# A change to a kernel

A Trainium2 kernel in raw Bass. Each change is traced through the code before it is run; then its result is given, and at the end why.

## The inputs

The reference program's inputs, by name, type and shape:

~~~text
L0_attn_x: float32 [1, 1024, 256]
L0_attn_wq: float32 [256, 2048]
L0_attn_w_down: float32 [256, 128]
L0_attn_w_up: float32 [128, 4096]
L0_attn_wo: float32 [2048, 256]
L0_ffn_router_w: float32 [64, 256]
L0_ffn_w1: float32 [64, 96, 256]
L0_ffn_v1: float32 [64, 96, 256]
L0_ffn_w2: float32 [64, 96, 256]
L0_c: float32 [1, 256]
L0_wmod: float32 [256, 1536]
L1_attn_ln_gamma: float32 [256]
L1_attn_ln_beta: float32 [256]
L1_attn_expand: float32 [1088, 256]
L1_attn_project: float32 [256, 512]
L1_attn_pos_mult: float32 []
L1_ffn_gate_w: float32 [8, 256]
L1_ffn_expert_wg: float32 [8, 352, 256]
L1_ffn_expert_wd: float32 [8, 256, 176]
L1_ffn_shared_wg: float32 [704, 256]
L1_ffn_shared_wd: float32 [256, 352]
L1_c: float32 [1, 256]
L1_wmod: float32 [256, 1536]
~~~

## The kernel

This version passes the check below. Parts that the changes do not touch are left out, as marked.

~~~python
from contextlib import ExitStack
import concourse.bass as bass
from concourse import mybir
F32 = mybir.dt.float32
F32R = mybir.dt.float32r
BF16 = mybir.dt.bfloat16
ALU = mybir.AluOpType
ACT = mybir.ActivationFunctionType
AX = mybir.AxisListType.X
P = 128
T = 1024
NT = T // P
D = 256
KD = D // P
H = 16
DH = 128
LAG = 7
QLAG = 3
# ... lines 19 to 31 left out
def wait_pos(eng, sem, count):
    if not isinstance(count, int) or count > 0:
        eng.wait_ge(sem, count)
def finish_modulation(dve, m, gneg, gsign, step):
    dve.tensor_scalar(m[:, :, 1, :], m[:, :, 1, :], 1.0, None, ALU.add).then_inc(step, 1)
    dve.tensor_scalar(gneg[:], m[:, :, 2, :], -1.0, 0.25, ALU.mult, ALU.max).then_inc(step, 1)
    dve.tensor_scalar(gsign[:], m[:, :, 2, :], 0.0, 2.0, ALU.is_ge, ALU.mult).then_inc(step, 1)
    dve.wait_ge(step, 3)
    dve.tensor_tensor(gneg[:], gneg[:], m[:, :, 2, :], ALU.max).then_inc(step, 1)
    dve.wait_ge(step, 4)
    dve.scalar_tensor_tensor(m[:, :, 2, :], gsign[:], -1.0, gneg[:], ALU.add, ALU.mult).then_inc(step, 1)
def modulation(nc, src, cst, late, modv, s_col, x_res, load_sem, norm_sems, stats, mv):
    with ExitStack() as ctx:
        c_col = ctx.enter_context(nc.sbuf_tensor("c_col", [P, 2, KD], F32))
        s_wide = ctx.enter_context(nc.sbuf_tensor("s_wide", [P, KD, P], F32))
        wmod = ctx.enter_context(nc.sbuf_tensor("wmod", [P, KD, 6 * D], F32))
        gneg = ctx.enter_context(nc.sbuf_tensor("gneg", [P, 2, D], F32))
        gsign = ctx.enter_context(nc.sbuf_tensor("gsign", [P, 2, D], F32))
        ps = [ctx.enter_context(nc.psum_tensor(f"mod_ps{i}", [P, 512], F32)) for i in range(3)]
        c_loaded, wmod_loaded, const_loaded = (nc.alloc_semaphore(n) for n in ("c_loaded", "wmod_loaded", "const_loaded"))
        silu_done, wide_done, mod_ready, mod_copied, gate_step = (
            nc.alloc_semaphore(n) for n in ("silu_done", "wide_done", "mod_ready", "mod_copied", "gate_step"))
        with nc.Block() as block:
            @block.sync
            def _(sp):
# ... lines 57 to 59 left out
                sp.dma_start(wmod[:], src["L0_wmod"].rearrange("(k p) n -> p k n", p=P)).then_inc(wmod_loaded, 16)
                sp.dma_start(x_res[:], src["L0_attn_x"].rearrange("o (n p) d -> p (o n) d", p=P)).then_inc(load_sem, 16)
                for dst, name in cst:
                    sp.dma_start(dst, src[name]).then_inc(const_loaded, 16)
                for dst, name, loaded in late:
                    sp.dma_start(dst, src[name]).then_inc(loaded, 16)
# ... lines 66 to 68 left out
            def _(act):
                act.wait_ge(c_loaded, 32)
                act.activation(s_col[:], c_col[:], ACT.Silu).then_inc(silu_done, 1)
            @block.tensor
            def _(pe):
                pe.wait_ge(wmod_loaded, 16)
                pe.wait_ge(wide_done, KD)
                for n in range(3):
                    for k in range(KD):
                        mm = pe.matmul(ps[n][:], s_wide[:, k, :], wmod[:, k, n * 512:(n + 1) * 512], start=(k == 0), stop=(k == KD - 1))
                    mm.then_inc(mod_ready, 1)
            @block.vector
            def _(dve):
                dve.wait_ge(silu_done, 1)
                for k in range(KD):
                    dve.tensor_copy(s_wide[:, k, :], s_col[:, 0, k:k + 1].to_broadcast([P, P])).then_inc(wide_done, 1)
                dve.wait_ge(load_sem, 16)
                for t in range(NT):
# ... lines 87 to 95 stand in the diff
            nc.alloc_semaphore("ln_" + n) for n in ("stats", "mv", "std", "rstd", "z", "h", "turned", "copied", "copied_k1", "cols"))
        self.norms = self.turns = self.folded = 0
def tile_stats(dve, sems, norm, x_t, stats, mv, t):
    dve.bn_stats(stats[:, t, :], x_t).then_inc(sems.stats, 1)
    dve.wait_ge(sems.stats, norm * NT + t + 1)
    dve.bn_aggr(mv[:, t, :], stats[:, t, :]).then_inc(sems.mv, 1)
def norm_tiles(nc, tag, sems, x, scale, shift, h, mv, eps_col, hT=None, ident=None, loads=None, next_stats=None):
    with ExitStack() as ctx:
# ... lines 104 to 106 left out
        ps = [ctx.enter_context(nc.psum_tensor(f"{tag}_ps{i}", [P, 512], F32)) for i in range(4)]
        norms, turns = sems.norms, sems.turns
        with nc.Block() as block:
# ... lines 110 to 114 left out
            def _(dve):
                for t in range(NT):
                    dve.scalar_tensor_tensor(z[:, t, :], x[:, t, :], mv[:, t, 0:1], scale, ALU.subtract, ALU.mult).then_inc(sems.z, 1)
# ... lines 118 to 121 left out
                for t in range(NT):
                    dve.wait_ge(sems.z, (norms - sems.folded) * NT + t + 1)
                    dve.scalar_tensor_tensor(h[:, t, :], z[:, t, :], rstd[:, t:t + 1], shift, ALU.mult, ALU.add).then_inc(sems.h, 1)
# ... lines 125 to 128 left out
            def _(act):
                act.activation(std[:], mv[:, :, 1], ACT.Sqrt, bias=eps_col[:]).then_inc(sems.std, 1)
# ... lines 131 to 147 left out
def norm_turned(nc, tag, sems, x, scale, shift, hT, mv, ident, eps_col, loads=None):
    with ExitStack() as ctx:
# ... lines 150 to 152 left out
        cols = ctx.enter_context(nc.sbuf_tensor(f"{tag}_cols", [P, 2, KD], F32))
        ps = [[ctx.enter_context(nc.psum_tensor(f"{tag}_ps{k}{i}", [P, 512], F32)) for i in range(2)] for k in range(KD)]
# ... lines 155 to 204 left out
def latent(nc, hT, ckvT, ckv, w_down, ident):
    with ExitStack() as ctx:
        ps = [ctx.enter_context(nc.psum_tensor(f"lat_ps{i}", [P, 512], F32)) for i in range(4)]
        lat_ready, lat_copied, turned, ckv_copied = (nc.alloc_semaphore("lat_" + n) for n in ("ready", "copied", "turned", "ckv_copied"))
        with nc.Block() as block:
            @block.tensor
            def _(pe):
# ... lines 212 to 215 left out
                for c in range(2):
# ... lines 217 to 219 left out
                    mm.then_inc(turned, 1)
            @block.vector
            def _(dve):
                for c in range(2):
                    dve.wait_ge(lat_ready, c + 1)
                    dve.tensor_copy(ckvT[:, c * 512:(c + 1) * 512], ps[c][:]).then_inc(lat_copied, 1)
            @block.scalar
            def _(act):
                for c in range(2):
                    act.wait_ge(turned, c + 1)
                    act.activation(ckv[:, 4 * c:4 * c + 4, :], ps[2 + c][:].rearrange("p (n l) -> p n l", n=4), ACT.Copy).then_inc(ckv_copied, 1)
def attention0(nc, src, hT, ckvT, ckv, outT, wv_t, wo, late_loaded, rope, rope_loaded, ident, ident_b, mask_b):
    with ExitStack() as ctx:
        def sb(name, shape, dt=F32):
# ... lines 234 to 249 stand in the diff
        sems = []
        def sem(n):
# ... lines 252 to 259 stand in the diff
        t_copied = [sem("t_copied0"), sem("t_copied1")]
        pv_done, o_copied, pool_steps = sem("pv_done"), sem("o_copied"), sem("pool_steps")
        wov_ready, wov_copied = sem("wov_ready"), sem("wov_copied")
        wq_d = src["wq_split"].rearrange("(k p) n -> p k n", p=P)
        wk_d = src["w_k"]
        def scores_view(slot, i):
            w = (i + 1) * P
            if w <= 512:
                return s_ps[slot][:, 0:1, 0:w], [(0, 0, w)]
            return s_ps[slot][:, 0:2, 0:w // 2], [(0, 0, w // 2), (1, w // 2, w)]
        def steps(eng, step):
# ... lines 271 to 276 left out
            for i in range(NT):
                step(H - 1, i, (H - 1) % 2)
            for i in range(3):
                step(H, i, H % 2)
        def at(h, i, u):
            if i < 0:
                h, i, u = h - 1, i + NT, 1 - u
            if i >= NT:
                h, i, u = h + 1, i - NT, 1 - u
# ... lines 286 to 298 stand in the diff
                    for b in range(2):
# ... lines 300 to 330 stand in the diff
                        for bank, lo, hi in parts:
                            top = max(hi, 2 * P)
                            for m, (q, k) in enumerate(((qk_hi, qk_hi), (qk_hi, qk_lo), (qk_lo, qk_hi))):
                                mm = pe.matmul(s_ps[i % 2][:, bank, 0:top - lo], q[u][:, 0, i * P:(i + 1) * P], k[u][:, 1, lo:top],
                                               start=(m == 0), stop=(m == 2 and hi < (i + 1) * P), skip_group_check=True)
# ... lines 336 to 341 stand in the diff
                            before = g - 2 if j == 0 else hp * 4 + tp - 4
                            wait_pos(pe, t_copied[j], before)
                            for kb in range(4 * j, min(4 * j + 4, tp + 1)):
                                mm = pe.transpose(t_ps[j][:, (kb % 4) * P:(kb % 4 + 1) * P],
                                                  probs[tp % 4][:, kb * P:(kb + 1) * P], ident[:])
                            mm.then_inc(t_ready[j], 1)
# ... lines 348 to 368 stand in the diff
                        pe.wait_ge(wov_copied, n - 3)
                    for v in range(2):
                        mm = pe.matmul(s_ps[n // 2 % 2][:, n % 2, v * D:(v + 1) * D], wv_t[:, 2 * n + v, :], wo[:, 2 * n + v, :],
                                       start=(v == 0), stop=True, skip_group_check=True)
                    mm.then_inc(wov_ready, 1)
                pe.wait_ge(wov_copied, H // 2)
# ... lines 375 to 393 stand in the diff
                    if real(h1):
                        dve.wait_ge(exp_done, g)
                        dve.reciprocal(rinv[:, t1 % 4:t1 % 4 + 1], rowsum[:, t1 % 4:t1 % 4 + 1]).then_inc(recip_done, 1)
                    if real(h):
                        dve.wait_ge(s_ready, g + 1)
                        dve.tensor_reduce(nmax[:, i % 4:i % 4 + 1], scores_view(i % 2, i)[0], mybir.AxisListType.XY, ALU.max,
                                          negate=True).then_inc(max_done, 1)
                    if real(hp) and tp >= 4:
                        dve.wait_ge(t_ready[1], hp * 4 + tp - 3)
                        wait_pos(dve, pv_done, g - 3)
                        w = tp - 3
                        dve.tensor_copy(probsT[tp % 2][:, 4:4 + w, :], t_ps[1][:, 0:w * P].rearrange("p (a c) -> p a c", a=w))\
                           .then_inc(t_copied[1], 1)
# ... lines 407 to 432 stand in the diff
                        w = min(tp + 1, 4)
                        act.activation(probsT[tp % 2][:, 0:w, :], t_ps[0][:, 0:w * P].rearrange("p (a c) -> p a c", a=w),
                                       ACT.Copy).then_inc(t_copied[0], 1)
                    if real(h):
                        act.wait_ge(max_done, g + 1)
                        view, parts = scores_view(i % 2, i)
# ... lines 439 to 479 stand in the diff
    with ExitStack() as ctx:
        wo_hi, wo_lo = (ctx.enter_context(nc.sbuf_tensor(f"wo_{n}", [P, H, D], F32R)) for n in ("hi", "lo"))
        o_hi, o_lo = ([ctx.enter_context(nc.sbuf_tensor(f"o_{n}{i}", [P, H, P], F32R)) for i in range(2)] for n in ("hi", "lo"))
        part = [ctx.enter_context(nc.sbuf_tensor(f"wo_part{i}", [P, D], F32)) for i in range(2)]
        ps = [ctx.enter_context(nc.psum_tensor(f"wo_ps{i}", [P, 512], F32)) for i in range(2)]
        y_ready, gated, added, hi_done, lo_done = (nc.alloc_semaphore("wo_" + n) for n in ("ready", "gated", "added", "hi_done", "lo_done"))
        def tile(t):
            return outT[:, :, t * P:(t + 1) * P]
        with nc.Block() as block:
# ... lines 489 to 492 left out
            def _(act):
                act.activation(wo_hi[:], wo[:], ACT.Copy).then_inc(hi_done, 1)
                for t in range(1, NT):
                    if t >= 3:
                        act.wait_ge(y_ready, t - 1)
                    act.activation(o_hi[t % 2][:], tile(t), ACT.Copy).then_inc(hi_done, 1)
# ... lines 499 to 533 left out
def route0(nc, loaded, rw, ones_b, before_b, tok_id, wmod, s_col, mod1, hT, h_stored, info, place, posT, ident):
    with ExitStack() as ctx:
        def sb(name, shape, dt=F32):
            return ctx.enter_context(nc.sbuf_tensor(name, shape, dt))
        def sem(n):
            return nc.alloc_semaphore("r0_" + n)
        s_wide = sb("s_wide1", [P, KD, P])
        mod_ps = [ctx.enter_context(nc.psum_tensor(f"mod1_ps{i}", [P, 512], F32)) for i in range(3)]
# ... lines 542 to 547 left out
        ps = [ctx.enter_context(nc.psum_tensor(f"r_ps{i}", [P, 512], F32)) for i in range(4)]
# ... lines 549 to 636 left out
class ExpertLoads0:
    RING = 4
    def __init__(self, nc, ctx, src, ident):
        def sb(name, shape, dt=F32):
            return ctx.enter_context(nc.sbuf_tensor(name, shape, dt))
        self.src, self.ident = src, ident
# ... lines 643 to 645 left out
        self.slot_c, self.own = sb("slot_c", [P, C0]), sb("e_own", [P, 3 * EPB])
        self.w_ready = [nc.alloc_semaphore(f"e0_w_ready{i}") for i in range(self.RING)]
        self.const_ready, self.y_ready = nc.alloc_semaphore("e0_const_ready"), nc.alloc_semaphore("e0_y_ready")
# ... lines 649 to 655 left out
def experts0(nc, src, load, norm_sems, stats, mv, h_rows, place, info, slot_c, own, posT, mod1, gate, x_res):
    with ExitStack() as ctx:
        def sb(name, shape, dt=F32):
            return ctx.enter_context(nc.sbuf_tensor(name, shape, dt))
        def sem(n):
            return nc.alloc_semaphore("e0_" + n)
        w_up, w_dn, sel, c_col = load.w_up, load.w_dn, load.sel, load.c_col
        w_ready, const_ready, y_ready = load.w_ready, load.const_ready, load.y_ready
# ... lines 664 to 675 left out
        gneg, gsign = sb("gneg1", [P, 2, D]), sb("gsign1", [P, 2, D])
# ... lines 677 to 688 left out
        def real(b):
            return 0 <= b < NSB
# ... lines 691 to 693 left out
        with nc.Block() as block:
# ... lines 695 to 699 left out
            def _(pe):
# ... lines 701 to 705 left out
                for b in STEPS:
# ... lines 707 to 741 left out
                    if real(b - 3):
                        pe.wait_ge(lo_done, b - 2)
                        pe.wait_ge(back_done, 2 * b - 4)
                        for t in range(NT):
                            for y in (y_hi, y_lo):
                                mm = pe.matmul(sum_ps[:, t // 2, t % 2, :], back[(b - 3) % 4][:, t * P:(t + 1) * P], y[(b - 3) % 2][:],
                                               start=(b == 3 and t % 2 == 0 and y is y_hi), stop=(b == NSB + 2 and y is y_lo),
                                               skip_group_check=True)
# ... lines 750 to 833 left out
def project1(nc, w_loaded, pos_loaded, w, pm, hT, qT, kT, value, catT, bias, mask_b):
    VAL, PRE = EXP1 - D, EXP1
    with ExitStack() as ctx:
        def sb(name, shape, dt=F32):
            return ctx.enter_context(nc.sbuf_tensor(name, shape, dt))
        def sem(n):
            return nc.alloc_semaphore("p1_" + n)
# ... lines 841 to 843 left out
        ps = [ctx.enter_context(nc.psum_tensor(f"p1_ps{i}", [P, 512], F32)) for i in range(8)]
        h_hi, h_lo = sb("h2_hi", [P, KD, T], F32R), sb("h2_lo", [P, KD, T], F32R)
        w_hi, w_lo = sb("expand_hi", [P, KD, 2 * EXP1], F32R), sb("expand_lo", [P, KD, 2 * EXP1], F32R)
        w_v = w[:, :, 6 * QK1:]
        pos_abs, pos_ln, pos_step = (sem(n) for n in ("pos_abs", "pos_ln", "pos_step"))
        hi_done, lo_done, qk_hi = (sem(n) for n in ("hi_done", "lo_done", "qk_hi"))
        qk_ready, qk_copied, v_ready, v_gate, v_done, l_ready, l_gate, l_done = (
            sem(n) for n in ("qk_ready", "qk_copied", "v_ready", "v_gate", "v_done", "l_ready", "l_gate", "l_done"))
# ... lines 852 to 941 left out
def attend1(nc, src, weights, norm_sems, stats, mv, qT, kT, value, catT, bias, hm, gate, x_res, ident):
    with ExitStack() as ctx:
        def sb(name, shape, dt=F32):
            return ctx.enter_context(nc.sbuf_tensor(name, shape, dt))
        def sem(n):
            return nc.alloc_semaphore("a1_" + n)
        proj = sb("proj1", [P, 4, D])
        s_sb = [sb(f"s1_{i}", [P, T]) for i in range(2)]
        probs = [sb(f"probs1_{i}", [P, T]) for i in range(3)]
        probsT = [sb(f"probs1T{i}", [P, NT, P]) for i in range(2)]
# ... lines 952 to 955 left out
        o_ps = ctx.enter_context(nc.psum_tensor("o1_ps", [P, 512], F32))
        y_ps = ctx.enter_context(nc.psum_tensor("y1_ps", [P, 512], F32))
        w_loaded, s_ready, biased, max_done, exp_done, recip_done, norm_done, pv_done, o_copied, y_ready, y_step, added = (
# ... lines 959 to 962 left out
        parts = [[(0, 0, (i + 1) * P)] if i < 4 else [(0, 0, (i + 1) * P // 2), (1, (i + 1) * P // 2, (i + 1) * P)] for i in range(NT)]
# ... lines 964 to 1068 left out
def route1(nc, loaded, rw, hT, combT_hi, combT_lo, h_hi, h_lo, ident):
    with ExitStack() as ctx:
        def sb(name, shape, dt=F32):
            return ctx.enter_context(nc.sbuf_tensor(name, shape, dt))
# ... lines 1073 to 1078 left out
        ps = ctx.enter_context(nc.psum_tensor("r1_ps", [P, 512], F32))
        turn_ps = [ctx.enter_context(nc.psum_tensor(f"r1_turn_ps{i}", [P, 512], F32)) for i in range(2)]
        logits_ready, shifted_done, exp_done, step_done, split_done, comb_done, comb_turned, comb_hi, comb_lo = (
            nc.alloc_semaphore("r1_" + n) for n in ("logits_ready", "shifted_done", "exp_done", "step_done", "split_done", "comb_done", "comb_turned", "comb_hi", "comb_lo"))
# ... lines 1083 to 1086 left out
        with nc.Block() as block:
# ... lines 1088 to 1115 left out
            def _(dve):
# ... lines 1117 to 1148 left out
                for j in range(2):
                    dve.wait_ge(comb_hi, j + 1)
                    cols = slice(j * 512, (j + 1) * 512)
                    dve.tensor_tensor(combT_lo[0:NE1, cols], turn_ps[j][0:NE1, :], combT_hi[0:NE1, cols], ALU.subtract).then_inc(comb_lo, 1)
class ExpertWeights1:
    def __init__(self, nc, ctx, src):
        def sb(name, shape, dt=F32):
            return [ctx.enter_context(nc.sbuf_tensor(f"{name}{i}", shape, dt)) for i in range(2)]
        self.src = src
# ... lines 1158 to 1160 left out
        self.ready = [nc.alloc_semaphore(f"w1_ready{i}") for i in range(2)]
        self.up_hi, self.up_split, self.dn_split = (nc.alloc_semaphore("w1_" + n) for n in ("up_hi", "up_split", "dn_split"))
    def load(self, sp, c, b):
# ... lines 1164 to 1171 left out
def experts1(nc, weights, h_hi, h_lo, combT_hi, combT_lo, gate, x_res, out):
    with ExitStack() as ctx:
        def sb(name, shape, dt=F32):
            return ctx.enter_context(nc.sbuf_tensor(name, shape, dt))
        def sem(n):
            return nc.alloc_semaphore("e1_" + n)
        UNITS, W = 2, T // 2
        wd, wu_hi, wu_lo, wd_hi, wd_lo = weights.wd, weights.wu_hi, weights.wu_lo, weights.wd_hi, weights.wd_lo
        w_ready, up_split, dn_split = weights.ready, weights.up_split, weights.dn_split
# ... lines 1181 to 1198 left out
        def real(c):
            return not isinstance(c, int) or 0 <= c < NC1
        with nc.Block() as block:
# ... lines 1202 to 1232 left out
            def _(pe):
                def product(out, b, g, toks):
                    for k in range(KD):
                        cols = slice((2 * k + g) * P, (2 * k + g + 1) * P)
# ... lines 1237 to 1239 left out
                def step(c, b):
                    if real(c):
                        pe.wait_ge(up_split, c + 1)
                        for q in range(UNITS):
                            toks = slice(q * W, (q + 1) * W)
                            unit = UNITS * c + q
# ... lines 1246 to 1253 left out
                    if real(c - 1):
                        first, last = isinstance(c, int) and c == 1, isinstance(c, int) and c == NC1
# ... lines 1256 to 1265 left out
            def _(act):
                def step(c, b):
                    if not real(c):
                        return
                    for q in range(UNITS + 1):
# ... lines 1271 to 1275 left out
                        if q >= 1:
                            act.wait_ge(act_done, n)
                            wait_pos(act, dn_done, c - 1)
                            act.activation(a_hi[b][:, (q - 1) * W:q * W], act_w[(q - 1) % 2][:], ACT.Copy).then_inc(hi_done, 1)
                steps(act, step)
            @block.vector
            def _(dve):
                def step(c, b):
                    if not real(c):
                        return
                    for q in range(UNITS + 1):
                        n = UNITS * c + q
                        if q < UNITS:
# ... lines 1289 to 1291 left out
                            dve.tensor_tensor(glu[q % 2][:], sil[q % 2][:], bank(b, q, 1)[:], ALU.mult).then_inc(glu_done, 1)
                        if q >= 1:
                            cols = slice((q - 1) * W, q * W)
                            dve.wait_ge(hi_done, n)
                            dve.tensor_tensor(a_lo[b][:, cols], act_w[(q - 1) % 2][:], a_hi[b][:, cols], ALU.subtract).then_inc(lo_done, 1)
                        if q < UNITS:
# ... lines 1298 to 1300 left out
                            dve.tensor_tensor(act_w[q % 2][:], glu[q % 2][:], bank(b, q, 2)[:], ALU.mult).then_inc(act_done, 1)
                steps(dve, step)
                dve.wait_ge(dn_done, NC1)
                for q in range(NT // 2):
                    dve.tensor_tensor(part[:, q], sum_ps[:, q], gate.unsqueeze(1).to_broadcast([P, 2, D]), ALU.mult).then_inc(gated, 1)
                dve.wait_ge(gated, NT // 2)
                for q in range(2, NT // 2):
                    x = x_res[:, 2 * q:2 * q + 2, :]
                    dve.tensor_tensor(x, x, part[:, q], ALU.add).then_inc(added_late, 1)
def rest(nc, src, norm_sems, stats, mv, x_res, row, modv, s_col, ident, mask_b, eps_col, out, stop):
    with ExitStack() as ctx:
        def sb(name, shape, dt=F32):
            return ctx.enter_context(nc.sbuf_tensor(name, shape, dt))
        posT = sb("posT", [P, T], BF16)
        place, info = sb("place", [P, NT, E0]), sb("info", [P, NT, NSB, INFO], BF16)
        load = ExpertLoads0(nc, ctx, src, ident)
        h_rows = nc.dram_tensor("h1_rows", (T, D), F32).ap()
        with ExitStack() as routing:
            h = routing.enter_context(nc.sbuf_tensor("h1", [P, NT, D], F32))
            hT = routing.enter_context(nc.sbuf_tensor("h1T", [P, KD, T], F32))
            rw = routing.enter_context(nc.sbuf_tensor("rw", [P, KD, E0], F32))
            ones_b, before_b = (routing.enter_context(nc.sbuf_tensor(n, [P, P], BF16)) for n in ("ones_b", "before_b"))
            tok_id = routing.enter_context(nc.sbuf_tensor("tok_id", [P, NT, 2], BF16))
            wmod = routing.enter_context(nc.sbuf_tensor("wmod1", [P, KD, 6 * D], F32))
            loaded, h_stored = nc.alloc_semaphore("r0_loaded"), nc.alloc_semaphore("r0_h_stored")
            norms = norm_sems.norms
            def loads(sp):
                for dst, name in ((rw, "router_t"), (ones_b, "ones_b"), (before_b, "before_b"), (tok_id, "tok_id"), (wmod, "wmod1_p")):
                    sp.dma_start(dst[:], src[name]).then_inc(loaded, 16)
                load.constants(sp)
                for t in range(NT):
                    sp.wait_ge(norm_sems.h, norms * NT + t + 1)
                    sp.dma_start(h_rows[t * P:(t + 1) * P, :], h[:, t, :]).then_inc(h_stored, 16)
# ... lines 1334 to 1341 stand in the diff
        def sb(name, shape, dt=F32):
            return ctx.enter_context(nc.sbuf_tensor(name, shape, dt))
        weights = ExpertWeights1(nc, ctx, src)
        layer1(nc, src, norm_sems, stats, mv, x_res, row, ident, mask_b, eps_col, weights)
        if stop < 4:
            return
        h_hi, h_lo = sb("h3_hi", [P, KD, T], F32R), sb("h3_lo", [P, KD, T], F32R)
        combT_hi, combT_lo = sb("combT_hi", [P, T], F32R), sb("combT_lo", [P, T], F32R)
        rw = sb("rw1", [P, KD, E1])
        with nc.sbuf_tensor("h3T", [P, KD, T], F32) as hT:
            rw_loaded = nc.alloc_semaphore("r1_loaded")
            norm_turned(nc, "ln4", norm_sems, x_res, row(1, 4), row(1, 3), hT, mv, ident, eps_col,
                        lambda sp: sp.dma_start(rw[:], src["gate_t"]).then_inc(rw_loaded, 16))
            route1(nc, rw_loaded, rw, hT, combT_hi, combT_lo, h_hi, h_lo, ident)
        experts1(nc, weights, h_hi, h_lo, combT_hi, combT_lo, row(1, 5), x_res, out)
def layer1(nc, src, norm_sems, stats, mv, x_res, row, ident, mask_b, eps_col, weights):
    with ExitStack() as ctx:
        def sb(name, shape, dt=F32):
            return ctx.enter_context(nc.sbuf_tensor(name, shape, dt))
        rows = sb("ln_rows", [P, 2, D])
        hm, hT, mv2 = sb("hm", [P, NT, D]), sb("h2T", [P, KD, T]), sb("mv2", [P, NT, 2])
# ... lines 1363 to 1365 left out
        rows_loaded, w_loaded, pos_loaded = (nc.alloc_semaphore("p1_" + n) for n in ("rows_loaded", "w_loaded", "pos_loaded"))
        def load_rows(sp):
            sp.dma_start(rows[:, 0, :], src["ln_gamma"].to_broadcast([P, D])).then_inc(rows_loaded, 16)
            sp.dma_start(rows[:, 1, :], src["ln_beta"].to_broadcast([P, D])).then_inc(rows_loaded, 16)
            sp.dma_start(w[:], src["expand_t"]).then_inc(w_loaded, 16)
            sp.dma_start(pm[:], src["pos_mult"].to_broadcast([P, 1])).then_inc(pos_loaded, 16)
            sp.dma_start(bias[:], src["rel"]).then_inc(pos_loaded, 16)
            sp.wait_ge(rows_loaded, 32)
        norm_tiles(nc, "ln2", norm_sems, x_res, row(1, 1), row(1, 0), hm, mv, eps_col, loads=load_rows, next_stats=(stats, mv2))
        norm_turned(nc, "ln3", norm_sems, hm, rows[:, 0, :], rows[:, 1, :], hT, mv2, ident, eps_col)
        project1(nc, w_loaded, pos_loaded, w, pm, hT, qT, kT, value, catT, bias, mask_b)
        attend1(nc, src, weights, norm_sems, stats, mv, qT, kT, value, catT, bias, hm, row(1, 2), x_res, ident)
def store(nc, x, out):
    with nc.semaphore("stored") as stored, nc.Block() as block:
        @block.sync
        def _(sp):
            sp.dma_start(out.rearrange("o (n p) d -> p (o n) d", p=P), x[:]).then_inc(stored, 16)
            sp.wait_ge(stored, 16)
def build(nc, src, out, stop=99):
    with ExitStack() as ctx:
# ... lines 1386 to 1392 stand in the diff
        s_col = sb("s_col", [P, 2, KD])
        stats, mv = sb("stats", [P, NT, 6]), sb("mv", [P, NT, 2])
# ... lines 1395 to 1408 stand in the diff
                ckv = first.enter_context(nc.sbuf_tensor("ckv", [P, NT, P], F32))
                wv_t = first.enter_context(nc.sbuf_tensor("wv_t", [P, H, P], F32))
                modulation(nc, src, consts + [(w_down[:], "w_down_p")],
                           [(wo[:], "wo_p", late_loaded), (wv_t[:], "wv_t", late_loaded), (rope[:], "rope", rope_loaded)],
                           modv, s_col, x_res, x_loaded, norm_sems, stats, mv)
                norm_turned(nc, "ln0", norm_sems, x_res, row(0, 1), row(0, 0), hT, mv, ident, eps_col)
                latent(nc, hT, ckvT, ckv, w_down, ident)
# ... lines 1416 to 1421 stand in the diff
def laid_out(inputs):
    import numpy as np
    a = {k: np.ascontiguousarray(v) for k, v in inputs.items()}
    f32 = np.float32
    wq = a["L0_attn_wq"].reshape(D, H, DH // 2, 2).transpose(0, 1, 3, 2).reshape(D, H * DH)
    wup = a["L0_attn_w_up"].reshape(P, H, 2, DH)
    wk = wup[:, :, 0].reshape(P, H, DH // 2, 2).transpose(0, 1, 3, 2).reshape(P, H * DH)
# ... lines 1429 to 1437 stand in the diff
        "L0_attn_x": a["L0_attn_x"], "wq_split": wq, "w_k": wk, "wv_t": wup[:, :, 1].transpose(2, 1, 0),
        "wo_p": a["L0_attn_wo"].reshape(H, DH, D).transpose(1, 0, 2),
        "w_down_p": a["L0_attn_w_down"].reshape(KD, P, P).transpose(1, 0, 2),
        "L0_c": a["L0_c"], "L1_c": a["L1_c"], "L0_wmod": a["L0_wmod"], "wmod1_p": a["L1_wmod"].reshape(KD, P, 6 * D).transpose(1, 0, 2),
        "rope": table, "ident": np.eye(P, dtype=f32), "ident_b": np.eye(P).astype(bf),
        "mask_b": np.where(upper, -3e38, 0.0).astype(bf), "eps": np.full((P, 1), EPS, f32),
    }
    experts, slots = np.arange(P), np.arange(SLOTS)
    w1 = np.stack([a["L0_ffn_w1"], a["L0_ffn_v1"]]).reshape(2, E0, F0, KD, P)
    out |= {
        "router_t": a["L0_ffn_router_w"].reshape(E0, KD, P).transpose(2, 1, 0),
        "ones_b": np.ones((P, P)).astype(bf), "before_b": upper.astype(bf),
        "slot_c": np.tile(np.arange(C0, dtype=f32), (P, 1)),
# ... lines 1451 to 1475 left out
def kernel(**inputs):
# ... lines 1477 to 1481 left out
    src = {n: nc.dram_tensor(f"in_{n}", a.shape, _mybir.dt.from_np(a.dtype), kind="ExternalInput").ap() for n, a in arrays.items()}
# ... lines 1483 to 1486 left out
~~~

## The check

Each version is built for the chip and then run in the instruction-level simulator with its race detector on. The run must end, and the outputs must be finite and agree with the reference within bounds. A version can fail by a data race, a semaphore race, a deadlock, NaN or inf, wrong values, a read of memory that it has not written, or a refusal by the build. The simulator fills memory that was never written with NaN and refuses most reads of bytes that still belong to an earlier tile.

## Change 1, to the kernel above

~~~diff
--- before.py
+++ after.py
@@ -87,9 +87,9 @@
                     tile_stats(dve, norm_sems, norm_sems.norms, x_res[:, t, :], stats, mv, t)
                 for n in range(3):
                     dve.wait_ge(mod_ready, n + 1)
-                    dve.tensor_copy(modv[:, 0, n * 512:(n + 1) * 512], ps[n][:]).then_inc(mod_copied, 1)
+                    dve.tensor_copy(modv[0][:, n * 512:(n + 1) * 512], ps[n][:]).then_inc(mod_copied, 1)
                 dve.wait_ge(mod_copied, 3)
-                finish_modulation(dve, modv[:, 0].rearrange("p (a b d) -> p a b d", a=2, b=3), gneg, gsign, gate_step)
+                finish_modulation(dve, modv[0][:].rearrange("p (a b d) -> p a b d", a=2, b=3), gneg, gsign, gate_step)
 class NormSems:
     def __init__(self, nc):
         self.stats, self.mv, self.std, self.rstd, self.z, self.h, self.turned, self.copied, self.copied_k1, self.cols = (
@@ -234,16 +234,18 @@
             return ctx.enter_context(nc.sbuf_tensor(name, shape, dt))
         def ps(name):
             return ctx.enter_context(nc.psum_tensor(name, [P, 512], F32))
-        w_q = [sb(f"w_q{b}", [P, KD, DH]) for b in range(2)]
-        w_k = [sb(f"w_k{b}", [P, DH]) for b in range(2)]
+        w_qk = [sb(f"w_qk{b}", [P, KD + 1, DH]) for b in range(2)]
+        w_hi = [sb(f"w_hi{b}", [P, KD + 1, DH], F32R) for b in range(2)]
+        w_lo = [sb(f"w_lo{b}", [P, KD + 1, DH], F32R) for b in range(2)]
+        hT_hi, hT_lo = sb("hT_hi", [P, KD, T], F32R), sb("hT_lo", [P, KD, T], F32R)
+        ckvT_hi, ckvT_lo = sb("ckvT_hi", [P, T], F32R), sb("ckvT_lo", [P, T], F32R)
         qk_hi = [sb(f"qk_hi{b}", [P, 2, T], F32R) for b in range(2)]
         qk_lo = [sb(f"qk_lo{b}", [P, 2, T], F32R) for b in range(2)]
-        rope_a = [sb(f"rope_a{b}", [P, 2, DH]) for b in range(2)]
-        rope_b = [sb(f"rope_b{b}", [P, 2, DH]) for b in range(2)]
-        rope_r = [sb(f"rope_r{b}", [P, 2, DH]) for b in range(4)]
-        turned = [sb(f"turned{b}", [P, 2, P]) for b in range(2)]
-        probs = [sb(f"probs{b}", [P, T]) for b in range(4)]
-        probsT = [sb(f"probsT{b}", [P, NT, P]) for b in range(2)]
+        probs = [sb(f"probs{b}", [P, (5 + b) * P]) for b in range(4)]
+        rope_a = [hT[:, 0, b * 512:(b + 1) * 512] for b in range(2)]
+        rope_b = [hT[:, 1, b * 512:(b + 1) * 512] for b in range(2)]
+        rope_r = [ckvT[:, b * 512:(b + 1) * 512] for b in range(2)]
+        probsT = [wv_t[:, b * NT:(b + 1) * NT, :] for b in range(2)]
         nmax, rowsum, rinv = sb("nmax", [P, 4]), sb("rowsum", [P, 4]), sb("rinv", [P, 4])
         s_ps = [ctx.enter_context(nc.psum_tensor(f"s_ps{b}", [P, 2, 512], F32)) for b in range(2)]
         t_ps, o_ps, pj_ps = [ps("t_ps0"), ps("t_ps1")], ps("o_ps"), ps("pj_ps")
@@ -252,8 +254,9 @@
             sems.append(nc.alloc_semaphore("a0_" + n))
             return sems[-1]
         w_ready = [sem("w_ready0"), sem("w_ready1")]
-        proj_done, ab_done, rope_done, qk_turned, qk_copied, qk_split = (
-            sem(n) for n in ("proj_done", "ab_done", "rope_done", "qk_turned", "qk_copied", "qk_split"))
+        x_hi, x_lo, x_lo1, w_hi_done, w_split = (sem(n) for n in ("x_hi", "x_lo", "x_lo1", "w_hi_done", "w_split"))
+        proj_done, ab_done, rope_done, qk_hi_done, qk_split = (
+            sem(n) for n in ("proj_done", "ab_done", "rope_done", "qk_hi_done", "qk_split"))
         s_ready, max_done, exp_done, recip_done, norm_done = (
             sem(n) for n in ("s_ready", "max_done", "exp_done", "recip_done", "norm_done"))
         t_ready = [sem("t_ready0"), sem("t_ready1")]
@@ -286,13 +289,21 @@
             return h, i, u, h * NT + i
         def real(h):
             return not isinstance(h, int) or 0 <= h < H
+        def unit(h, i, u):
+            if i < 0:
+                h, i, u = h - 1, i + NT, 1 - u
+            return h + 1, 1 - u, i // 2, 4 * (h + 1) + i // 2
+        def coming(h):
+            return not isinstance(h, int) or 1 <= h < H
+        def half(j):
+            return slice(j // 2 * 512, (j // 2 + 1) * 512)
         with nc.Block() as block:
             @block.sync
             def _(sp):
                 def load(h, b):
-                    wait_pos(sp, proj_done, NT * (h - 1))
-                    sp.dma_start(w_q[b][:], wq_d[:, :, bass.ds(h * DH, DH)]).then_inc(w_ready[b], 16)
-                    sp.dma_start(w_k[b][:], wk_d[:, bass.ds(h * DH, DH)]).then_inc(w_ready[b], 16)
+                    wait_pos(sp, w_split, h - 1)
+                    sp.dma_start(w_qk[b][:, 0:KD, :], wq_d[:, :, bass.ds(h * DH, DH)]).then_inc(w_ready[b], 16)
+                    sp.dma_start(w_qk[b][:, KD, :], wk_d[:, bass.ds(h * DH, DH)]).then_inc(w_ready[b], 16)
                 load(0, 0)
                 load(1, 1)
                 with sp.Fori(1, H // 2) as pair:
@@ -300,31 +311,25 @@
                         load(2 * pair + b, b)
             @block.tensor
             def _(pe):
-                def project(h, i, u, n):
+                def project(h, u, j, n):
                     wait_pos(pe, ab_done, n)
-                    pe.wait_ge(w_ready[u], 16 * h + 32 - 16 * u)
-                    for k in range(KD):
-                        pe.matmul(pj_ps[:, 0:DH], hT[:, k, i * P:(i + 1) * P], w_q[u][:, k, :],
-                                  start=(k == 0), stop=(k == KD - 1))
-                    pe.matmul(pj_ps[:, DH:2 * DH], ckvT[:, i * P:(i + 1) * P], w_k[u][:],
-                              start=False, stop=True, skip_group_check=True).then_inc(proj_done, 1)
-                def turn_qk(n, b, g):
-                    pe.wait_ge(rope_done, n + 1)
-                    wait_pos(pe, o_copied, g - 3)
-                    wait_pos(pe, qk_copied, n)
-                    for j in range(2):
-                        mm = pe.transpose(o_ps[:, (2 + j) * P:(3 + j) * P], rope_r[b][:, j, :], ident[:])
-                    mm.then_inc(qk_turned, 1)
+                    if j == 0:
+                        pe.wait_ge(w_split, h + 1)
+                    parts = [(k, hT_hi[:, k, half(j)], hT_lo[:, k, half(j)]) for k in range(KD)]
+                    if j % 2:
+                        parts = [(KD, ckvT_hi[:, half(j)], ckvT_lo[:, half(j)])]
+                    for m, (k, x_h, x_l) in enumerate(parts):
+                        pe.matmul(pj_ps[:], w_hi[u][:, k, :], x_h, start=(m == 0), stop=False)
+                        pe.matmul(pj_ps[:], w_lo[u][:, k, :], x_h, start=False, stop=False)
+                        mm = pe.matmul(pj_ps[:], w_hi[u][:, k, :], x_l, start=False, stop=(m == len(parts) - 1))
+                    mm.then_inc(proj_done, 1)
                 def step(h, i, u):
                     g = h * NT + i
-                    hn, tn, un, n = at(h, i + LAG, u)
                     hp, tp, up, _ = at(h, i - 2, u)
                     hv, tv, _, _ = at(h, i - 3, u)
-                    hl = at(h, i + LAG - QLAG, u)[0]
-                    if real(hl):
-                        turn_qk(n - QLAG, (i + LAG - QLAG) % 4, g)
                     if real(h):
-                        pe.wait_ge(qk_split, g + (2 if i == 0 else 1))
+                        if i % 4 == 0:
+                            pe.wait_ge(qk_split, 4 * h + 2 + i // 2)
                         wait_pos(pe, exp_done, g - 1)
                         _, parts = scores_view(i % 2, i)
                         d0 = i * P
@@ -336,6 +341,10 @@
                         mm = pe.matmul(s_ps[i % 2][:, bank, d0 - lo:d0 - lo + P], ident_b[:], mask_b[:],
                                        start=False, stop=True, skip_group_check=True)
                         mm.then_inc(s_ready, 1)
+                    if i % 2:
+                        hn, un, j, n = unit(h, i, u)
+                        if coming(hn):
+                            project(hn, un, j, n)
                     if real(hp):
                         pe.wait_ge(norm_done, g - 1)
                         for j in range(tp // 4 + 1):
@@ -348,21 +357,23 @@
                     if real(hv):
                         pe.wait_ge(t_copied[0], g - 2)
                         wait_pos(pe, o_copied, g - 3)
-                        if real(hl):
-                            pe.wait_ge(qk_copied, n - QLAG + 1)
                         for kb in range(tv + 1):
                             if kb == 4:
                                 pe.wait_ge(t_copied[1], hv * 4 + tv - 3)
                             mm = pe.matmul(o_ps[:, 0:P], ckv[:, kb, :], probsT[tv % 2][:, kb, :],
                                            start=(kb == 0), stop=(kb == tv))
                         mm.then_inc(pv_done, 1)
-                    if real(hn):
-                        project(hn, tn, un, n)
                 for n in range(H // 2):
-                    if QLAG <= n < LAG:
-                        turn_qk(n - QLAG, (n - QLAG) % 4, 0)
-                    if n < LAG:
-                        project(0, n, 0, n)
+                    if 3 <= n < 7:
+                        if n == 3:
+                            pe.wait_ge(x_lo, 1)
+                        if n == 4:
+                            pe.wait_ge(x_lo, 2)
+                        if n == 5:
+                            pe.wait_ge(x_lo1, 1)
+                        if n == 6:
+                            pe.wait_ge(x_lo, 3)
+                        project(0, 0, n - 3, n - 3)
                     if n == 0:
                         pe.wait_ge(late_loaded, 32)
                     if n >= 4:
@@ -375,19 +386,19 @@
                 steps(pe, step)
             @block.vector
             def _(dve):
-                def rope_products(i, n, b):
+                def rope_first(j, n):
                     dve.wait_ge(proj_done, n + 1)
                     wait_pos(dve, rope_done, n - 1)
-                    x = pj_ps[:, 0:2 * DH].rearrange("p (a d) -> p a d", a=2)
-                    half, cos, sin = DH // 2, rope[:, 0, i], rope[:, 1, i]
-                    dve.tensor_tensor(rope_a[b][:].rearrange("p a (s d) -> p a s d", s=2), x.rearrange("p a (s d) -> p a s d", s=2),
-                                      cos.unsqueeze(2).to_broadcast([P, 2, 2, half]), ALU.mult)
-                    dve.scalar_tensor_tensor(rope_b[b][:, :, 0:half], x[:, :, half:DH], -1.0, sin, ALU.mult, ALU.mult)
-                    dve.tensor_tensor(rope_b[b][:, :, half:DH], x[:, :, 0:half], sin, ALU.mult).then_inc(ab_done, 1)
+                    dve.tensor_tensor(rope_a[j % 2], pj_ps[:], rope[:, 0, half(j)], ALU.mult)
+                    dve.tensor_tensor(rope_b[j % 2][0:P // 2], pj_ps[P // 2:P, :], rope[P // 2:P, 1, half(j)], ALU.mult)
+                def rope_second(j):
+                    dve.tensor_tensor(rope_b[j % 2][P // 2:P], pj_ps[0:P // 2, :], rope[0:P // 2, 1, half(j)], ALU.mult).then_inc(ab_done, 1)
+                def split_weights(h, u):
+                    dve.wait_ge(w_hi_done, h + 1)
+                    dve.scalar_tensor_tensor(w_lo[u][:, 0:KD, :], w_qk[u][:, 0:KD, :], DH ** -0.5, w_hi[u][:, 0:KD, :], ALU.mult, ALU.subtract)
+                    dve.tensor_tensor(w_lo[u][:, KD, :], w_qk[u][:, KD, :], w_hi[u][:, KD, :], ALU.subtract).then_inc(w_split, 1)
                 def step(h, i, u):
                     g = h * NT + i
-                    hn, tn, un, n = at(h, i + LAG, u)
-                    hl, tl, ul, nl = at(h, i + LAG - QLAG, u)
                     h1, t1, _, _ = at(h, i - 1, u)
                     hp, tp, up, _ = at(h, i - 2, u)
                     ho, to, _, _ = at(h, i - 3, u)
@@ -407,26 +418,47 @@
                     if real(ho):
                         dve.wait_ge(pv_done, g - 2)
                         dve.tensor_copy(outT[:, ho, to * P:(to + 1) * P], o_ps[:, 0:P]).then_inc(o_copied, 1)
-                    if real(hn):
-                        rope_products(tn, n, (i + LAG) % 2)
+                    if i % 2 == 0:
+                        hn, un, j, n = unit(h, i - 1, u)
+                        if coming(hn):
+                            rope_second(j)
+                    if i == 0 and coming(h + 1):
+                        split_weights(h + 1, 1 - u)
+                    if i % 2 == 1:
+                        hn, un, j, n = unit(h, i, u)
+                        if coming(hn):
+                            rope_first(j, n)
+                dve.wait_ge(x_hi, 1)
+                dve.tensor_tensor(hT_lo[:, :, half(0)], hT[:, :, half(0)], hT_hi[:, :, half(0)], ALU.subtract).then_inc(x_lo, 1)
+                split_weights(0, 0)
+                for c in range(2):
+                    dve.wait_ge(x_hi, 2 + 2 * c)
+                    dve.tensor_tensor(ckvT_lo[:, half(2 * c)], ckvT[:, half(2 * c)], ckvT_hi[:, half(2 * c)], ALU.subtract).then_inc(x_lo, 1)
+                dve.wait_ge(x_lo1, 1)
                 dve.wait_ge(rope_loaded, 16)
-                for n in range(LAG):
-                    rope_products(n, n, n % 2)
+                for j in range(4):
+                    rope_first(j, j)
+                    rope_second(j)
                 steps(dve, step)
             @block.scalar
             def _(act):
-                def copy_qk(i, u, n):
-                    act.wait_ge(qk_turned, n + 1)
-                    wait_pos(act, qk_split, n - 1)
-                    x = o_ps[:, 2 * P:4 * P].rearrange("p (a c) -> p a c", a=2)
-                    act.activation(qk_hi[u][:, :, i * P:(i + 1) * P], x, ACT.Copy)
-                    act.activation(turned[i % 2][:], x, ACT.Copy).then_inc(qk_copied, 1)
+                def high_qk(u, j, n):
+                    act.wait_ge(rope_done, n + 1)
+                    act.activation(qk_hi[u][:, j % 2, half(j)], rope_r[j % 2], ACT.Copy).then_inc(qk_hi_done, 1)
+                def high_weights(h, u):
+                    act.wait_ge(w_ready[u], 16 * h + 32 - 16 * u)
+                    wait_pos(act, proj_done, 4 * (h - 1))
+                    act.activation(w_hi[u][:, 0:KD, :], w_qk[u][:, 0:KD, :], ACT.Copy, scale=DH ** -0.5)
+                    act.activation(w_hi[u][:, KD, :], w_qk[u][:, KD, :], ACT.Copy).then_inc(w_hi_done, 1)
                 def step(h, i, u):
                     g = h * NT + i
-                    hl, tl, ul, nl = at(h, i + LAG - QLAG, u)
                     hp, tp, up, _ = at(h, i - 2, u)
-                    if real(hl):
-                        copy_qk(tl, ul, nl)
+                    if i % 2:
+                        hn, un, j, n = unit(h, i - 2, u)
+                        if coming(hn):
+                            high_qk(un, j, n)
+                    if i == 0 and coming(h + 1):
+                        high_weights(h + 1, 1 - u)
                     if real(hp):
                         act.wait_ge(t_ready[0], g - 1)
                         wait_pos(act, pv_done, g - 3)
@@ -439,41 +471,44 @@
                         out = probs[i % 4][:, 0:(i + 1) * P].rearrange("p (a c) -> p a c", a=len(parts))
                         act.activation(out, view, ACT.Exp, bias=nmax[:, i % 4:i % 4 + 1],
                                        accum_out=rowsum[:, i % 4:i % 4 + 1]).then_inc(exp_done, 1)
+                act.activation(hT_hi[:, :, half(0)], hT[:, :, half(0)], ACT.Copy).then_inc(x_hi, 1)
+                high_weights(0, 0)
+                act.activation(ckvT_hi[:, half(0)], ckvT[:, half(0)], ACT.Copy).then_inc(x_hi, 1)
+                act.activation(hT_hi[:, :, half(2)], hT[:, :, half(2)], ACT.Copy).then_inc(x_hi, 1)
+                act.activation(ckvT_hi[:, half(2)], ckvT[:, half(2)], ACT.Copy).then_inc(x_hi, 1)
                 for n in range(H // 2):
-                    if QLAG <= n < LAG:
-                        copy_qk(n - QLAG, 0, n - QLAG)
+                    if n >= 4:
+                        high_qk(0, n - 4, n - 4)
                     act.wait_ge(wov_ready, n + 1)
                     act.activation(wo[:, 2 * n:2 * n + 2, :], s_ps[n // 2 % 2][:, n % 2, :].rearrange("p (v d) -> p v d", v=2),
                                    ACT.Copy).then_inc(wov_copied, 1)
                 steps(act, step)
             @block.gpsimd
             def _(pool):
-                def rope_sum(n, b, r):
+                def rope_sum(j, n):
                     pool.wait_ge(ab_done, n + 1)
-                    wait_pos(pool, qk_turned, n - 3)
-                    pool.tensor_tensor(rope_r[r][:], rope_a[b][:], rope_b[b][:], ALU.add).then_inc(rope_done, 1)
-                def split_qk(i, u, n):
-                    pool.wait_ge(qk_copied, n + 1)
-                    cols = slice(i * P, (i + 1) * P)
-                    pool.tensor_tensor(qk_lo[u][:, :, cols], turned[i % 2][:], qk_hi[u][:, :, cols], ALU.subtract).then_inc(qk_split, 1)
+                    pool.tensor_tensor(rope_r[j % 2], rope_a[j % 2], rope_b[j % 2], ALU.add).then_inc(rope_done, 1)
+                def split_qk(u, j, n):
+                    pool.wait_ge(qk_hi_done, n + 1)
+                    pool.tensor_tensor(qk_lo[u][:, j % 2, half(j)], rope_r[j % 2], qk_hi[u][:, j % 2, half(j)], ALU.subtract).then_inc(qk_split, 1)
                 def step(h, i, u):
                     g = h * NT + i
-                    hn, _, _, n = at(h, i + LAG, u)
-                    hl, tl, ul, nl = at(h, i + LAG - QLAG, u)
                     h1, t1, _, _ = at(h, i - 1, u)
                     if real(h1):
                         pool.wait_ge(recip_done, g)
                         pool.sem_inc(pool_steps, 1)
                         p = probs[t1 % 4][:, 0:(t1 + 1) * P]
                         pool.tensor_scalar(p, p, rinv[:, t1 % 4:t1 % 4 + 1], 1.0, ALU.mult, ALU.mult).then_inc(norm_done, 1)
-                    if real(hl):
-                        split_qk(tl, ul, nl)
-                    if real(hn):
-                        rope_sum(n, (i + LAG) % 2, (i + LAG) % 4)
-                for n in range(LAG):
-                    if n >= QLAG:
-                        split_qk(n - QLAG, 0, n - QLAG)
-                    rope_sum(n, n % 2, n % 4)
+                    hn, un, j, n = unit(h, i - 2 if i % 2 else i - 1, u)
+                    if coming(hn) and i % 2:
+                        split_qk(un, j, n)
+                    elif coming(hn):
+                        rope_sum(j, n)
+                pool.wait_ge(x_hi, 3)
+                pool.tensor_tensor(hT_lo[:, :, half(2)], hT[:, :, half(2)], hT_hi[:, :, half(2)], ALU.subtract).then_inc(x_lo1, 1)
+                for j in range(4):
+                    rope_sum(j, j)
+                    split_qk(0, j, j)
                 steps(pool, step)
     return sems
 def output0(nc, done_sems, norm_sems, stats, mv, outT, wo, gate, x_res):
@@ -1334,8 +1369,8 @@
                 for b in range(load.RING):
                     load(sp, b, b)
             norm_tiles(nc, "ln1", norm_sems, x_res, row(0, 4), row(0, 3), h, mv, eps_col, hT, ident, loads)
-            route0(nc, loaded, rw, ones_b, before_b, tok_id, wmod, s_col, modv[:, 1], hT, h_stored, info, place, posT, ident)
-        experts0(nc, src, load, norm_sems, stats, mv, h_rows, place, info, load.slot_c, load.own, posT, modv[:, 1], row(0, 5), x_res)
+            route0(nc, loaded, rw, ones_b, before_b, tok_id, wmod, s_col, modv[1][:], hT, h_stored, info, place, posT, ident)
+        experts0(nc, src, load, norm_sems, stats, mv, h_rows, place, info, load.slot_c, load.own, posT, modv[1][:], row(0, 5), x_res)
     if stop < 3:
         return
     with ExitStack() as ctx:
@@ -1386,7 +1421,7 @@
         def sb(name, shape, dt=F32):
             return ctx.enter_context(nc.sbuf_tensor(name, shape, dt))
         x_res = sb("x_res", [P, NT, D])
-        modv = sb("modv", [P, 2, 6 * D])
+        modv = [sb("modv0", [P, 6 * D])]
         ident, ident_b = sb("ident", [P, P]), sb("ident_b", [P, P], BF16)
         mask_b = sb("mask_b", [P, P], BF16)
         eps_col = sb("eps_col", [P, 1])
@@ -1395,14 +1430,14 @@
         x_loaded = nc.alloc_semaphore("x_loaded")
         norm_sems = NormSems(nc)
         def row(l, j):
-            return modv[:, l, j * D:(j + 1) * D]
+            return modv[l][:, j * D:(j + 1) * D]
         consts = [(ident[:], "ident"), (ident_b[:], "ident_b"), (mask_b[:], "mask_b"), (eps_col[:], "eps")]
         with ExitStack() as inner:
             outT = inner.enter_context(nc.sbuf_tensor("outT", [P, H, T], F32))
             wo = inner.enter_context(nc.sbuf_tensor("wo", [P, H, D], F32))
             late_loaded, rope_loaded = nc.alloc_semaphore("late_loaded"), nc.alloc_semaphore("rope_loaded")
             with ExitStack() as first:
-                rope = first.enter_context(nc.sbuf_tensor("rope", [P, 2, NT, 2, DH // 2], F32))
+                rope = first.enter_context(nc.sbuf_tensor("rope", [P, 2, T], F32))
                 w_down = first.enter_context(nc.sbuf_tensor("w_down", [P, KD, P], F32))
                 hT = first.enter_context(nc.sbuf_tensor("hT", [P, KD, T], F32))
                 ckvT = first.enter_context(nc.sbuf_tensor("ckvT", [P, T], F32))
@@ -1416,6 +1451,7 @@
                 done_sems = attention0(nc, src, hT, ckvT, ckv, outT, wv_t, wo, late_loaded, rope, rope_loaded, ident, ident_b, mask_b)
             output0(nc, done_sems, norm_sems, stats, mv, outT, wo, row(0, 2), x_res)
         if stop > 1:
+            modv.append(sb("modv1", [P, 6 * D]))
             rest(nc, src, norm_sems, stats, mv, x_res, row, modv, s_col, ident, mask_b, eps_col, out, stop)
         if stop < 4:
             store(nc, x_res, out)
@@ -1429,9 +1465,7 @@
     inv_freq = (1.0 / 10000.0 ** (np.arange(0, DH, 2, dtype=f32) / f32(DH))).astype(f32)
     ang = np.arange(T, dtype=f32)[:, None] * inv_freq[None, :]
     cos, sin = np.cos(ang).astype(f32), np.sin(ang).astype(f32)
-    table = np.stack([cos, sin])
-    table = np.stack([table * f32(DH ** -0.5), table], axis=2)
-    table = table.reshape(2, NT, P, 2, DH // 2).transpose(2, 0, 1, 3, 4)
+    table = np.stack([np.concatenate([cos.T, cos.T]), np.concatenate([sin.T, -sin.T])], axis=1)
     upper = np.arange(P)[None, :] > np.arange(P)[:, None]
     bf = np.dtype("bfloat16")
     out = {
~~~

### Trace

1. The diff in order:
 - `modulation` and `row`: the `modv` tensor becomes a list, `modv0` now and `modv1` appended before `rest`.
 - `attention0` buffers: `w_qk`, `w_hi`, `w_lo`, `hT_hi/lo`, `ckvT_hi/lo` are new; `probs` shrinks; `rope_a/b` lie in `hT`, `rope_r` in `ckvT`, `probsT` in `wv_t`.
 - Semaphores: `x_hi, x_lo, x_lo1, w_hi_done, w_split, qk_hi_done` are new; `qk_turned, qk_copied` go.
 - `unit`, `coming`, `half`; weight loads gated by `w_split`.
 - PE: `project` fills all of `pj_ps`; `turn_qk` goes.
 - DVE, ACT and Pool: rope in halves, hi/lo splits.
 - Host: a transposed rope table, `[P, 2, T]`.

2. Space at `attention0`, in bytes per partition. Outer: x_res 8192, modv0 6144, ident 512, ident_b 256, mask_b 256, eps 4, s_col 16, stats 192, mv 64 = 15636. outT 65536, wo 16384, rope 8192, w_down 1024, hT 8192, ckvT 4096, ckv 4096, wv_t 8192 bring 131348. Inside: w_qk, w_hi, w_lo 9216; hT_hi/lo 16384; ckvT_hi/lo 8192; qk 32768; probs (5+6+7+8)·512 = 13312; small 48 = 79920. The total is 211268. The Trainium skill, on SBUF size, gives 224 − 16, about 208 KiB, so about 1,500 remain, more than alignment of a few small tensors takes. PSUM: 4+2+1+1 = 8 banks, unchanged.

3. `probs[b]` holds (5+b) tiles. Query tile i uses i % 4: i=4 needs 5 (b=0), i=5 needs 6, i=6 needs 7, i=7 needs 8 (b=3). It fits exactly.

4. Does `rope_a/b` overwrite live `hT`? Readers are ACT (`x_hi` 1 and 3), DVE `hT_lo` half 0, and Pool `hT_lo` half 2. Before `rope_first(0, 0)` DVE passes `x_hi >= 4`, `x_lo1 >= 1` and `proj_done >= 1`. The last came from PE after `x_lo >= 1`, so even DVE's own earlier read is complete. `latent`'s matmuls belong to an earlier block. Closed.

5. Does `rope_r` overwrite live `ckvT`? ACT's reads end at `x_hi` 4, and DVE's `ckvT_lo` instructions precede the one raising `ab_done`, which Pool awaits. VectorE is a strict FIFO per the Trainium skill's TensorE page, and `ab_done` is reached only after `proj_done`. For reuse, `rope_sum(n)` follows `split_qk(n-2)`, which waited `qk_hi_done >= n-1`, so ACT has read the slot. Pool's read of its own `rope_sum` output comes after `rope_done` → ACT → `qk_hi_done`. Closed.

6. `probsT` in `wv_t`: 16 blocks, slots 0–7 and 8–15. The first write is ACT's after `t_ready[0]`, which PE raises in `steps`, after the last wov matmul and `wov_copied >= 8`. Nothing later reads `wv_t` as weights.

7. Prologue by hand. ACT: x_hi=1, w_hi_done=1, x_hi=2,3,4. DVE: x_lo=1, w_split=1, then `x_hi` 2 and 4 give x_lo=2,3. Pool: x_lo1=1. PE n=3 waits x_lo 1 and w_split 1, unit 0; n=4 waits x_lo 2, `ab_done` 1; n=5 waits x_lo1, `ab_done` 2; n=6 waits x_lo 3, `ab_done` 3. ACT n=4 needs rope_done 1, available once unit 0 is projected at PE n=3. DVE unit 3 needs rope_done 2, that is Pool after split 0, which needs ACT n=4; that needs wov_ready 4 from PE n=3. ACT n=7 needs rope_done 4, behind split 2 from ACT n=6. No cycle.

8. Unit numbering in `steps`. The opening trips are left out; the tail shown peels h=15 and three steps of 16. PE projects at i=1,3,5,7 → j=0..3 of h+1. DVE does first at the same i, second at i=2,4,6 and the next head's 0, where `unit(h,-1)` gives head h, j=3, n=4h+3. Pool sums at 2,4,6,0 and splits at 3,5,7,1, as ACT's `high_qk`. At h=0, i=0 and 1, hn=0 is not `coming`, right because the prologue did unit 3. At h=15, n=63 still runs; at 16 none does.

9. Could a score read unfinished q or k? PE waits `4h+2` at i=0 and `4h+4` at i=4. At h=15 those are 62 and 64; 64 units exist. Tiles 0–3 touch columns below 512 (`top` is at most 512); tiles 4–7 use both halves. Writes for h+1 begin after PE's step (h,1), past head h-1's scores in the same buffer.

10. Middle trip for deadlock, h=5, i=3: PE project n=25 waits `ab_done` 25, DVE's second at i=2. That DVE step needs scores i=2, transposes and PV of PE step 2, all issued earlier. ACT step 3 starts with rope_done 25 from Pool step 2, fed by that DVE step; it needs nothing from ACT step 3. DVE's first waits proj_done 26, issued before PE's step 3 transposes. It progresses.

11. Weights. `load(h)` waits `w_split >= h-1`, so head h-2's readers are done (DVE's split follows `w_hi_done`). `w_ready[u]` reaches 16h+32−16u: h=2 gives 64, h=15 gives 256. `high_weights(h)` waits `proj_done >= 4(h-1)`, the end of head h-2. Project waits `w_split >= h+1`. DVE's `w_lo` write inherits this through `w_hi_done`.

12. `pj_ps` is full width: PE waits `ab_done >= n`, raised on the third DVE read. Three products per part, `start` only at the first, `stop` at the last; both k parts accumulate. Operands are F32R written by rounding copies or subtractions. `o_ps` is left to PV alone, so the removed `qk_copied` wait guards nothing.

13. Values. Rows 0–63 are x1, 64–127 x2. `rope_b[0:64] = x2·(−sin)` from table rows 64–127; `rope_b[64:128] = x1·sin`. Table concatenates [sin, −sin], so signs agree with the former −x2·sin. The scale moved from the table's q half into both `w_hi` and `w_lo` for q only. Token order is natural in both. Each half-partition operation has one PSUM and one SBUF input on the same start; the VectorE page warns only of two SBUF inputs in different quadrants. The shifted output, 64 to 0, is at quadrant starts. GpSimd touches only SBUF.

14. `modv[1]`: `row(1, …)` and the `modv[1][:]` arguments occur only in `rest`, after the append; `route0`'s writer lines are left out, receiving the same shape.

15. No fault was found. The riskiest access is DVE's write of `rope_a` over `hT`, closed by `dve.wait_ge(x_lo1, 1)`, `x_hi >= 4` and `proj_done`; remaining doubt lies with the about 1,500 spare bytes and builder treatment of shifted partitions. The forecast is a pass.

Verdict before the run: it passes the check (chance of passing: 86 in 100).

### Result

The version passed the check.

## Why change 1 passed

A near version read memory that it had not written, or went out of bounds:

~~~text
RuntimeError: Attempt to read data for sbuf tensor modv1 (id: 61) accessed memory that's potentially conflicting with
  - wu0 (line 1191, 
~~~

From that version to this one:

~~~diff
--- before.py
+++ after.py
@@ -1347,5 +1347,4 @@
         def sb(name, shape, dt=F32):
             return ctx.enter_context(nc.sbuf_tensor(name, shape, dt))
-        modv.append(sb("modv1", [P, 6 * D]))
         posT = sb("posT", [P, T], BF16)
         place, info = sb("place", [P, NT, E0]), sb("info", [P, NT, NSB, INFO], BF16)
@@ -1453,4 +1452,5 @@
             output0(nc, done_sems, norm_sems, stats, mv, outT, wo, row(0, 2), x_res)
         if stop > 1:
+            modv.append(sb("modv1", [P, 6 * D]))
             rest(nc, src, norm_sems, stats, mv, x_res, row, modv, s_col, ident, mask_b, eps_col, out, stop)
         if stop < 4:
~~~

The easiest place to break was the lifetime of `modv1`. The old single `modv` lived in `build`'s outer stack. Now `modv.append(sb("modv1", [P, 6 * D]))` stands in `build`, so its `sb` enters the outer `ctx`, and the bytes stay owned until all of `rest` has run.

They are needed that long. After the first `with ExitStack() as ctx:` of `rest` closes, `layer1` reads `row(1, 1)`, `row(1, 0)` and `row(1, 2)`, and `rest` reads `row(1, 4)`, `row(1, 3)` and `row(1, 5)`.

The near version made the same append inside that first stack, through its local `sb`. The stack freed `modv1` on exit while the Python list still held its handle, and later tensors could take the bytes. The message says so: a read of `modv1` "potentially conflicting with" `wu0`. Likely `wu0` is one of `ExpertWeights1`'s buffers, whose allocations are left out. Which `row(1, …)` read was refused is not shown. The deciding rule, that a tensor's bytes are released when its context exits, comes from the code's `enter_context` use, and the message confirms it.

Waiting for `experts0` to end before appending is not possible either, since `route0` and `experts0` take `modv[1][:]`; a scope around both parts serves. On a chip the near version would likely read overwritten modulation values: not run.

The trace in hindsight. The forecast was right. No single step decided it; steps 2 to 13 closed the attention changes and their numbers recount, the 211268 bytes included.

Step 14 is false where it says the uses "occur only in `rest`, after the append": `row(1, 1)`, `row(1, 0)` and `row(1, 2)` are in `layer1`. The step tested only that the append comes first, never which stack owns the bytes, so the near version's fault would have passed it.

Step 8 leaned on left-out opening trips, and step 14 on the left-out writer in `route0`; the allocations that step 2 sums for `attention0` are all printed. The pass settles both doubts of step 15 for the build and simulator: space suffices and the shifted partitions are accepted.

To carry over. When one long-lived tensor is split and a part is allocated later into a shared list, find the `ExitStack` that owns the new part and check that every read through the list, helpers like `row` and called functions included, falls before that stack closes.
